# A change to a kernel

A Trainium2 kernel in raw Bass. Each change is traced through the code before it is run; then its result is given, and at the end why.

## The inputs

From the reference program:

~~~python
kernel_name = 'mk_gnn_ffn_d2_gnn_r16_5592f5'
~~~

The reference program's inputs, by name, type and shape:

~~~text
x: float32 [3125, 256]
src: int32 [103125]
dst: int32 [103125]
L0_gnn_W: float32 [4, 64, 256]
L0_gnn_att: float32 [4, 128]
L0_ffn_sW1: float32 [256, 256]
L0_ffn_sb1: float32 [256]
L0_ffn_sW2: float32 [256, 128]
L0_ffn_sb2: float32 [128]
L0_ffn_sW3: float32 [128, 256]
L0_ffn_sb3: float32 [256]
L0_ffn_eW1: float32 [4, 256, 128]
L0_ffn_eb1: float32 [4, 128]
L0_ffn_eW2: float32 [4, 128, 64]
L0_ffn_eb2: float32 [4, 64]
L0_ffn_eW3: float32 [4, 64, 256]
L0_ffn_eb3: float32 [4, 256]
L0_ffn_gW: float32 [256, 4]
L0_ffn_gb: float32 [4]
L1_gnn_W1: float32 [256, 256]
L1_gnn_b1: float32 [256]
L1_gnn_W2: float32 [256, 256]
L1_gnn_b2: float32 [256]
L1_gnn_a: float32 [1]
L1_ffn_attention_mask: float32 [8, 1, 1, 256]
L1_ffn_wr: float32 [256, 1]
L1_ffn_br: float32 [1]
L1_ffn_w1: float32 [256, 1024]
L1_ffn_b1: float32 [1024]
L1_ffn_w2: float32 [1024, 256]
L1_ffn_b2: float32 [256]
~~~

## The kernel

This version passes the check below. Parts that the changes do not touch are left out, as marked.

~~~python
import concourse.bass as bass
from concourse import mybir
from contextlib import ExitStack, contextmanager
FP32 = mybir.dt.float32
BF16 = mybir.dt.bfloat16
FP32R = mybir.dt.float32r
I32 = mybir.dt.int32
ALU = mybir.AluOpType
ACT = mybir.ActivationFunctionType
AXX = mybir.AxisListType.X
N = 3125
P = 125
T = N // P
U = 5
F = 256
KF = F // 128
HEADS = 4
DH = F // HEADS
# ... lines 19 to 35 left out
D1 = DH + 1
W3 = 3 * D1
# ... lines 38 to 41 left out
SPLIT = ((0, 112), (112, P))
# ... lines 43 to 48 left out
        def sb(name, shape, dt):
            return ctx.enter_context(nc.sbuf_tensor(name, shape, dt))
        def pb(name, shape, dt):
            return ctx.enter_context(nc.psum_tensor(name, shape, dt))
        def sem(name):
            sems.append(ctx.enter_context(nc.semaphore(name)))
            return sems[-1]
# ... lines 56 to 74 left out
def normalize_batch(v, X, H, MV, rstd, i, hready, t_ready, dve, first):
    for u in range(U):
        t = i * U + u
        if not first:
            dve.wait_ge(t_ready, 3 * (i - 1) + u // 2 + 1)
        v.tensor_scalar(H[:, u, :], X[:, bass.ds(t, 1), :].rearrange("p a f -> p (a f)"),
                        MV[:, bass.ds(t, 1), 0:1].rearrange("p a b -> p (a b)"),
                        rstd[:, bass.ds(t, 1)], ALU.subtract, ALU.mult).then_inc(hready, 1)
# ... lines 83 to 100 left out
def copy_transposed(act, a, ps_t, HT, t_ready, product_ready, ht_ready):
    def batch(i, first):
        for b, tiles in enumerate(BANKS):
            act.wait_ge(t_ready, 3 * i + b + 1)
            if not first:
                act.wait_ge(product_ready, 3 * (i - 1) + b + 1)
            n = len(tiles)
            a.activation(HT[:, :, tiles[0] * P:(tiles[0] + n) * P].rearrange("p q (u c) -> p u q c", c=P),
                         ps_t[:, b, 0:n * KF * P].rearrange("p (u q c) -> p u q c", u=n, c=P), ACT.Copy).then_inc(ht_ready, 1)
# ... lines 110 to 112 left out
def transpose_batch(pe, t_, k, H, ps_t, h_ready, ht_ready, t_ready, i, first):
    for b, tiles in enumerate(BANKS):
        if not first:
# ... lines 116 to 122 left out
def edges_and_projection_phase(k):
# ... lines 124 to 126 left out
    with scope(nc) as (sb, pb, sem):
# ... lines 128 to 204 left out
        with nc.Block() as block:
            @block.sync
            def _(sp):
                for lo_, hi_ in SPLIT:
                    sp.dma_start(dst_i[lo_:hi_, :], k.dst.rearrange("(p c) -> p c", p=P)[lo_:hi_]).then_inc(loaded, 16)
                    sp.dma_start(src_i[lo_:hi_, :], k.src.rearrange("(p c) -> p c", p=P)[lo_:hi_]).then_inc(loaded, 16)
                for lo_, hi_ in ((0, 112), (112, P - 1)):
                    sp.dma_start(nxt_i[lo_:hi_, :], k.dst[1:1 + (P - 1) * ROW].rearrange("(p c) -> p c", c=ROW)[lo_:hi_]).then_inc(loaded, 16)
                sp.dma_start(nxt_i[P - 1:P, 0:ROW - 1], k.dst[E - ROW + 1:E].rearrange("(p c) -> p c", p=1)).then_inc(loaded, 16)
                sp.dma_start(nxt_i[P - 1:P, ROW - 1:ROW], k.dst[E - 1:E].rearrange("(p c) -> p c", p=1)).then_inc(loaded, 16)
                for lo_, hi_ in SPLIT:
                    sp.dma_start(X[lo_:hi_, :, :], k.x.rearrange("(t p) f -> p t f", p=P)[lo_:hi_]).then_inc(x_loaded, 16)
                sp.dma_start(w_rows[:, :, :],
                             k.L0_gnn_W.rearrange("h o i -> (h o) i").rearrange("(q r) i -> r q i", r=128)).then_inc(w_loaded, 16)
                for j in range(2):
                    sp.dma_start(att_b[:, j, :, :],
                                 k.L0_gnn_att[:, j * DH:(j + 1) * DH].unsqueeze(0).to_broadcast([P, HEADS, DH])).then_inc(att_loaded, 16)
# ... lines 222 to 224 left out
                for lo_, hi_ in SPLIT:
                    sp.dma_start(flat[0:E].rearrange("(p c) -> p c", p=P)[lo_:hi_], key[lo_:hi_, :]).then_inc(key_stored, 16)
                sp.dma_start(flat[E:SROWS * SEG].rearrange("(p c) -> p c", p=1), pad[:, :]).then_inc(key_stored, 16)
                with sp.Fori(0, U) as i:
                    sp.wait_ge(zs_ready, i + 1)
                    for u in range(U):
                        for lo_, hi_ in SPLIT:
                            sp.dma_start(k.z_dram[:, bass.ds(i * U + u, 1), lo_:hi_, :].rearrange("h a p c -> p (a h) c"),
                                         z[lo_:hi_, u, :, :]).then_inc(zs_free, 16)
# ... lines 234 to 262 left out
            def _(dve):
# ... lines 264 to 287 left out
                dve.sem_inc(z_free, 3)
# ... lines 289 to 307 left out
                v.tensor_tensor(out=seg_f[:, :, :], in0=off[:, :, :], in1=base[:, :].unsqueeze(2).to_broadcast([P, U, NSEG]), op=ALU.add)
# ... lines 309 to 377 left out
            def _(act):
                act.sem_inc(zs_free, 32 * U)
                act.wait_ge(wt_psum, 1)
                a.activation(wT[:, :, :], ps_w[:, :, :], ACT.Copy)
# ... lines 382 to 387 left out
                a.activation(esT[:, :, :].rearrange("r j p -> r (j p)"), ps_t[0:HEADS * T, 0, 0:2 * P], ACT.Copy)
# ... lines 389 to 396 left out
                for q in range(KF):
                    for r in range(KF):
                        t_.transpose(ps_w[:, q, r * 128:(r + 1) * 128], w_rows[:, r, q * 128:(q + 1) * 128], k.ident[:, :])
                t_.drain().then_inc(wt_psum, 1)
                pe.wait_ge(wt_ready, 1)
                pe.wait_ge(seg_ready, 1)
                t_.transpose(ps_h[0:1, 0:P], span1[:, :], k.ident[0:P, 0:P])
                t_.drain().then_inc(span_psum, 1)
                def products(i):
                    for b, tiles in enumerate(BANKS):
                        pe.wait_ge(ht_ready, 3 * i + b + 1)
                        pe.wait_ge(z_free, 3 * i + b + 1)
                        for s, u in enumerate(tiles):
                            for q in range(KF):
                                last = t_.matmul(ps_z[0:P, b, s * F:(s + 1) * F], HT[:, q, u * P:(u + 1) * P], wT[:, q, :],
                                                 start=(q == 0), stop=(q == KF - 1))
                        last.then_inc(z_ready, 1)
                transpose_batch(pe, t_, k, H, ps_t, h_ready, ht_ready, t_ready, 0, True)
                with pe.Fori(1, U) as i:
                    transpose_batch(pe, t_, k, H, ps_t, h_ready, ht_ready, t_ready, i, False)
                    products(i - 1)
                products(U - 1)
                pe.wait_ge(es_done, 1)
                t_.transpose(ps_t[0:HEADS * T, 0, 0:P], k.es[:, :, :].rearrange("p t h -> p (t h)"), k.ident[0:P, 0:P])
                t_.transpose(ps_t[0:HEADS * T, 0, P:2 * P], k.ed[:, :, :].rearrange("p t h -> p (t h)"), k.ident[0:P, 0:P]).then_inc(esT_psum, 1)
                pe.wait_ge(ends_done, 1)
                t_.transpose(ps_w[0:2 * HEADS, 0, 0:P], ends[:, :, :].rearrange("p j h -> p (j h)"), k.ident[0:P, 0:P])
                t_.drain().then_inc(ends_psum, 1)
                pe.wait_ge(diag_done, 1)
                t_.matmul(ps_w[0:P, 0, 0:2 * HEADS], k.ones[0:2 * HEADS, 0:P], diag8[:, :], start=True, stop=True)
                t_.drain().then_inc(limits_psum, 1)
                pe.wait_ge(cut_ready, 1)
                pe.wait_ge(esT_done, 1)
                transpose_cuts(t_, k, rq, lo, ps_q, ps_l)
                t_.drain().then_inc(cut_psum, 1)
def cut_keys(nc, v, low, win, rel, rq_i, rq, lo):
    for j in range(U):
        v.scalar_tensor_tensor(out=rel[:, j, :], in0=low[:, j:j + 1].to_broadcast([P, WIN]), scalar=-float(G * N),
                               in1=win[:, j, :], op0=ALU.mult, op1=ALU.add)
    v.drain()
    v.tensor_scalar(rq_i[:, :, :], rel[:, :, :], 1.0 / P, 0.5 / P - 0.5, ALU.mult, ALU.add)
    v.drain()
    v.tensor_copy(rq[:, :, :], rq_i[:, :, :])
    v.drain()
    v.scalar_tensor_tensor(out=lo[:, :, :], in0=rq[:, :, :], scalar=-float(P), in1=rel[:, :, :], op0=ALU.mult, op1=ALU.add)
    v.drain()
    v.tensor_scalar(rq[:, :, :], rq[:, :, :], -1.0, float(P), ALU.max, ALU.min)
    v.drain()
def transpose_cuts(t_, k, rq, lo, ps_q, ps_l):
    for j in range(U):
        for c in range(2):
            n = 2 * j + c
            for cut, ps in ((rq, ps_q), (lo, ps_l)):
                t_.transpose(ps[:, n // 4, (n % 4) * P:(n % 4 + 1) * P], cut[:, j, c * 128:(c + 1) * 128], k.ident[0:P, 0:P])
def copy_cuts(v, k, ps_q, ps_l):
    for cut, ps in ((k.rowG, ps_q), (k.colG, ps_l)):
        for j in range(U):
            for c in range(2):
                n = 2 * j + c
                v.tensor_copy(cut[:, j * T:(j + 1) * T, :, c],
                              ps[:, n // 4, (n % 4) * P:(n % 4 + 1) * P].rearrange("p (b g) -> p b g", g=U))
    v.drain()
HB = [(0, 1, 2), (3, 4)]
PAIR = [0, 1, 2, 0, 1]
BACK = [2, 2, 5, 3, 3]
TQ = 4
TR_AFTER = [(0, 1), (2,), (3, 4), (5,), (6,)]
NTB = (T + TQ - 1) // TQ
def zparts(k):
    return k.arena[:, :].rearrange("p (t h e c d) -> p t h e c d", t=T, h=HEADS, e=2, c=3)
def count_phase(k):
    nc = k.nc
    v, a, t_ = nc.vector, nc.scalar, nc.tensor
    with scope(nc) as (sb, pb, sem):
        iota_rep = sb("iota_rep", [128, U, P, 2], BF16)
        hots = U * U * P * 2
        row_hot, col_hot = (k.x_mem[:, :, :].rearrange("p t f -> p (t f)").bitcast(BF16)[:, c * hots:(c + 1) * hots]
                            .rearrange("p (u g r c) -> p u g r c", u=U, g=U, c=2) for c in range(2))
        blk = sb("blk", [P, 2, T, QB], BF16)
        tr = sb("tr", [P, 2, N], BF16)
        u_dst = sb("u_dst", [P, T, HEADS], FP32)
# ... lines 478 to 484 stand in the diff
        ps_tr = pb("ps_tr", [128, 2, 512], FP32)
        hot_done, hist_done, blk_done = sem("hot_done"), sem("hist_done"), sem("blk_done")
# ... lines 487 to 492 stand in the diff
                for gg in range(U):
                    v.tensor_copy(iota_rep[:, gg, :, :], k.iota_row[:, :].unsqueeze(2).to_broadcast([128, P, 2]))
                v.drain()
                top_b = k.top[:, :].unsqueeze(1).to_broadcast([P, T, HEADS])
                v.tensor_tensor(out=src_exp[:, :, :, 0], in0=k.es[:, :, :], in1=top_b, op=ALU.subtract)
                v.tensor_tensor(out=u_dst[:, :, :], in0=k.ed[:, :, :], in1=top_b, op=ALU.add)
                v.tensor_scalar(k.es_mask[:, :, :], k.es[:, :, :], MASK_SCALE, None, ALU.mult)
                v.drain()
                v.tensor_scalar(src_exp[:, :, :, 1], src_exp[:, :, :, 0], 0.01, None, ALU.mult)
                v.tensor_scalar(k.dst_exp[:, :, :, 1], u_dst[:, :, :], 0.01, None, ALU.mult)
                v.drain()
                v.tensor_tensor(out=m_dst[:, :, :], in0=u_dst[:, :, :], in1=k.dst_exp[:, :, :, 1], op=ALU.max)
                v.drain()
# ... lines 506 to 515 stand in the diff
                                            .to_broadcast([128, U, P, 2]), op=ALU.is_equal).then_inc(hot_done, 1)
# ... lines 517 to 545 stand in the diff
                a.drain().then_inc(exps_done, 1)
                def hist_out(i, u):
                    act.wait_ge(hist_done, U * i + u + 1)
                    for b, groups in enumerate(HB):
                        n = len(groups) * G
                        last = a.activation(
                            blk[:, bass.ds((i // U) % 2, 1), :,
                                bass.ds((i % U) * P + u * G * U + groups[0] * G, n)].rearrange("p a t d -> p (a t) d"),
                            ps[0:P, PAIR[u], b, 0:n * T].rearrange("p (d t) -> p t d", t=T), ACT.Copy)
                    last.then_inc(blk_done, 1)
                def tr_out(i, banks):
                    for r in banks:
                        n = min(TQ, T - r * TQ)
# ... lines 559 to 573 stand in the diff
            def _(pe):
                def histogram(i, u):
                    pe.wait_ge(hot_done, 2 * (U * i + u + 1))
                    pe.wait_ge(blk_done, U * i + u + 1 - BACK[u] + U)
                    for b, groups in enumerate(HB):
                        for s, gg in enumerate(groups):
                            for c in range(2):
                                last = t_.matmul(ps[0:P, PAIR[u], b, s * P:(s + 1) * P],
                                                 col_hot[:, u, gg, :, c], row_hot[:, u, gg, :, c],
                                                 start=(c == 0), stop=(c == 1))
                    last.then_inc(hist_done, 1)
                def transposes(i, banks):
                    for r in banks:
                        pe.wait_ge(tr_done, NTB * i + r + 1 + (1 if r == 0 else 0))
                        for s in range(min(TQ, T - r * TQ)):
                            last = t_.matmul(ps_tr[0:P, r % 2, s * P:(s + 1) * P],
                                             blk[:, bass.ds((i // U) % 2, 1), r * TQ + s, bass.ds((i % U) * P, P)].rearrange("p a d -> p (a d)"),
                                             k.ident_bf[0:P, 0:P], start=True, stop=True)
                        last.then_inc(tr_psum, 1)
                for u in range(U):
                    histogram(0, u)
                with pe.Fori(1, T) as i:
                    for u in range(U):
                        histogram(i, u)
                        if u == 0:
                            pe.wait_ge(blk_done, U * i + U)
                        transposes(i - 1, TR_AFTER[u])
                pe.wait_ge(blk_done, U * T + U)
                transposes(T - 1, range(NTB))
            @block.sync
            def _(sp):
                sp.sem_inc(blk_stored, 64)
                sp.sem_inc(tr_stored, 64)
                sp.sem_inc(z_read, 1)
# ... lines 608 to 617 stand in the diff
                            sp.dma_start(k.countsT.rearrange("(t p) s -> t p s", p=P)[bass.ds(i, 1), lo_:hi_, :].rearrange("a p s -> (a p) s"),
                                         tr[lo_:hi_, bass.ds(i % 2, 1), :].rearrange("p a s -> p (a s)")).then_inc(tr_stored, 16)
                    sp.wait_ge(blk_stored, 32 * j + 64)
                    for lo_, hi_ in SPLIT:
                        sp.dma_start(k.counts[:, bass.ds(j * QB, QB)].rearrange("(t p) d -> p t d", p=P)[lo_:hi_],
                                     blk[lo_:hi_, bass.ds(j % 2, 1), :, :].rearrange("p a t d -> p (a t) d")).then_inc(blk_stored, 16)
                sp.wait_ge(blk_stored, 32 * U + 64)
                sp.wait_ge(tr_stored, 32 * T + 64)
def more_windows_phase(k, r):
    nc = k.nc
    v, t_, g = nc.vector, nc.tensor, nc.gpsimd
    with scope(nc) as (sb, pb, sem):
        low_i = sb("w_low_i", [P, U], I32)
        low = sb("w_low", [P, U], FP32)
        off_i = sb("w_off_i", [P, U, NSEG], I32)
        off = sb("w_off", [P, U, NSEG], FP32)
        seg_f = sb("w_seg_f", [P, U, NSEG], FP32)
        seg_i = sb("w_seg_i", [P, U, NSEG], I32)
        win = sb("w_win", [P, U, WIN], FP32)
        rel = sb("w_rel", [P, U, WIN], FP32)
        rq_i = sb("w_rq_i", [P, U, WIN], I32)
        rq = sb("w_rq", [P, U, WIN], FP32)
        lo = sb("w_lo", [P, U, WIN], FP32)
        ps_q = pb("w_ps_q", [128, 3, 512], FP32)
        ps_l = pb("w_ps_l", [128, 3, 512], FP32)
        consts, seg_ready, cut_ready, cut_psum = sem("w_consts"), sem("w_seg"), sem("w_cut"), sem("w_cut_psum")
        with nc.Block() as block:
            @block.gpsimd
            def _(pool):
                g.iota(low_i[:, :], pattern=[[P, U]], base=0, channel_multiplier=1)
                g.iota(off_i[:, :, :], pattern=[[0, U], [1, NSEG]], base=0, channel_multiplier=0)
                g.drain()
                g.tensor_copy(low[:, :], low_i[:, :])
                g.tensor_copy(off[:, :, :], off_i[:, :, :])
                g.drain().then_inc(consts, 1)
                pool.wait_ge(seg_ready, 1)
                for j in range(U):
                    for s in range(NSEG):
                        g.indirect_dma_start(out=win[:, j, s * SEG:(s + 1) * SEG], out_offset=None, in_=k.key_dram,
                                             in_offset=bass.IndirectOffsetOnAxis(ap=seg_i[:, j, s:s + 1], axis=0)).then_inc(k.more_in, 16)
            @block.vector
            def _(dve):
                dve.wait_ge(consts, 1)
                v.tensor_scalar(k.base[:, :], k.base[:, :], float(NSEG), None, ALU.add)
                v.drain()
                v.tensor_tensor(out=seg_f[:, :, :], in0=off[:, :, :], in1=k.base[:, :].unsqueeze(2).to_broadcast([P, U, NSEG]), op=ALU.add)
                v.drain()
                v.tensor_scalar(seg_i[:, :, :], seg_f[:, :, :], float(SROWS - 1), None, ALU.min)
                v.drain().then_inc(seg_ready, 1)
                dve.wait_ge(k.more_in, 16 * U * NSEG * r)
                cut_keys(nc, v, low, win, rel, rq_i, rq, lo)
                v.nop().then_inc(cut_ready, 1)
                dve.wait_ge(cut_psum, 1)
                copy_cuts(v, k, ps_q, ps_l)
            @block.tensor
            def _(pe):
                pe.wait_ge(cut_ready, 1)
                transpose_cuts(t_, k, rq, lo, ps_q, ps_l)
                t_.drain().then_inc(cut_psum, 1)
def clear_low_phase(k):
    nc = k.nc
    with scope(nc) as (sb, pb, sem):
        zero = sb("zero_rows", [P, N], BF16)
        zero_set, cleared = sem("zero_set"), sem("cleared")
        with nc.Block() as block:
            @block.vector
            def _(dve):
                nc.vector.memset(zero[:, :], 0.0)
                nc.vector.drain().then_inc(zero_set, 1)
            @block.sync
            def _(sp):
                sp.wait_ge(zero_set, 1)
                with sp.Fori(0, T) as t:
                    sp.dma_start(k.counts_low[bass.ds(t * P, P), :], zero[:, :]).then_inc(cleared, 16)
                sp.wait_ge(cleared, 16 * T)
def more_counts_phase(k):
    nc = k.nc
    v, t_ = nc.vector, nc.tensor
    with scope(nc) as (sb, pb, sem):
        iota_rep = sb("m_iota", [128, U, P, 2], BF16)
# ... lines 698 to 706 left out
        with nc.Block() as block:
            @block.sync
            def _(sp):
                sp.sem_inc(stored, 32)
# ... lines 711 to 719 left out
            def _(dve):
                for gg in range(U):
                    v.tensor_copy(iota_rep[:, gg, :, :], k.iota_row[:, :].unsqueeze(2).to_broadcast([128, P, 2]))
                v.drain()
                with dve.Fori(0, T) as i:
                    for u in range(U):
                        for cut, hot in ((k.rowG, row_hot), (k.colG, col_hot)):
                            v.tensor_tensor(out=hot[:, :, :, :], in0=iota_rep[:, :, :, :],
                                            in1=cut[:, bass.ds(i * U + u, 1), :, :].rearrange("q a g c -> q (a g) c").unsqueeze(2)
                                            .to_broadcast([128, U, P, 2]), op=ALU.is_equal)
# ... lines 730 to 737 left out
                    for part in (high, low):
                        v.tensor_tensor(out=acc[:, :, :], in0=acc[:, :, :], in1=part[:, :, :], op=ALU.add)
# ... lines 740 to 742 left out
                    v.tensor_tensor(out=low[:, :, :], in0=acc[:, :, :], in1=high[:, :, :], op=ALU.subtract)
# ... lines 744 to 755 left out
def transpose_counts_phase(k, name, counts, countsT, with_max):
    nc = k.nc
    v, t_ = nc.vector, nc.tensor
    with scope(nc) as (sb, pb, sem):
# ... lines 760 to 768 left out
        with nc.Block() as block:
            @block.sync
            def _(sp):
                sp.sem_inc(stored, 16)
                if with_max:
                    for h in range(HEADS):
                        sp.dma_start(es_row[:, h, :].rearrange("q (t p) -> q t p", p=P),
                                     k.es_dram[:, h, :].unsqueeze(0).to_broadcast([P, T, P])).then_inc(es_loaded, 16)
# ... lines 777 to 791 left out
            def _(dve):
                if with_max:
                    dve.wait_ge(es_loaded, 16 * HEADS)
                with dve.Fori(0, T) as i:
# ... lines 796 to 800 left out
                    if with_max:
                        v.tensor_scalar(absent[:, :], tr[:, :], 0.0, -BIG, ALU.is_equal, ALU.mult)
                        v.drain()
                        for h in range(HEADS):
                            v.tensor_tensor_reduce(out=junk[:, :], in0=es_row[:, h, :], in1=absent[:, :], scale=1.0,
# ... lines 806 to 814 left out
def gat_attend_phase(k, name, planes):
# ... lines 816 to 821 left out
    with scope(nc) as (sb, pb, sem):
# ... lines 823 to 829 left out
        zt = sb(name + "z_tile", [P, RC, D1], FP32)
        e1 = sb(name + "exp_full", [P, R1, N], FP32)
        e2 = sb(name + "exp_slope", [P, R2, N], FP32)
        sums = k.arena[0:D1, 8 * N:10 * N].bitcast(FP32)
# ... lines 834 to 843 left out
        with nc.Block() as block:
            @block.sync
            def _(sp):
# ... lines 847 to 850 left out
                with sp.Fori(0, HEADS) as h:
                    sp.wait_ge(exp_done, 2 * TT * h + 2)
                    for j in range(2):
                        sp.dma_start(row_b[:, bass.ds(h % 2, 1), j, :].rearrange("p a n -> p (a n)"),
                                     k.rows_dram[j, bass.ds(h, 1)].rearrange("a t p -> a (t p)").to_broadcast([P, N])).then_inc(row_in, 16)
                    for t in range(TT):
                        sp.wait_ge(pv_done, TT * h + t + 1 - last_use(t, RC, TT) + TT)
                        sp.dma_start(cnt[:, t % RC, :], planes[t // T][(t % T) * P:(t % T + 1) * P, :]).then_inc(cz_in[t % RC], 16)
                        sp.dma_start(zt[:, t % RC, :], k.z_dram[bass.ds(h, 1), t % T].rearrange("a p c -> (a p) c")).then_inc(cz_in[t % RC], 16)
            @block.vector
            def _(dve):
# ... lines 862 to 871 left out
                v.tensor_tensor(out=rows[:, 0, :, :].rearrange("p h t -> p t h"), in0=k.ed[:, :, :], in1=ec[:, :, :], op=ALU.subtract)
                v.scalar_tensor_tensor(out=rows[:, 1, :, :].rearrange("p h t -> p t h"), in0=k.ed[:, :, :], scalar=0.01,
                                       in1=ec[:, :, :], op0=ALU.mult, op1=ALU.subtract)
                v.drain().then_inc(rows_ready, 1)
                def back(h, r):
                    n = min(7, T - 7 * r)
                    dve.wait_ge(back_psum, NR * h + r + 2)
                    v.tensor_copy(k.acc[:, bass.ds(h, 1), 7 * r:7 * r + n, :].rearrange("p a t c -> p (a t c)"),
                                  ps_t[0:P, 0:n * D1]).then_inc(back_out, 1)
                def head(h, first):
                    for t in range(TT):
# ... lines 883 to 888 left out
                        if not first and t >= 3 and (t - 3) % 2 == 0 and (t - 3) // 2 < NR:
# ... lines 890 to 896 left out
            def _(act):
                act.sem_inc(exp_done, 2 * TT + 2)
                act.sem_inc(e2_free, TT)
                act.sem_inc(pv_done, TT)
                act.sem_inc(head_out, NC)
                act.sem_inc(back_psum, 1)
                act.wait_ge(rows_psum, 1)
                a.activation(rowsT[:, :, :], ps[0:HEADS * T, 0:2, 0:P], ACT.Copy)
                a.drain().then_inc(rowsT_ready, 1)
                def head_sums(h):
                    for c in range(NC):
# ... lines 908 to 911 left out
                        a.activation(sums[:, 512 * c:512 * c + n], ps[0:D1, c, 0:n], ACT.Copy).then_inc(head_out, 1)
                def head(h, first):
                    if not first:
                        a.drain()
                    a.activation(es_now[:, 0, :], k.es[:, :, bass.ds(h, 1)].rearrange("p t a -> p (t a)"), ACT.Copy)
                    a.activation(es_now[:, 1, :], k.es[:, :, bass.ds(h, 1)].rearrange("p t a -> p (t a)"), ACT.Copy, scale=0.01)
                    a.drain()
                    act.wait_ge(row_in, 32 * (h + 1))
                    act.sem_inc(act_passed, 1)
                    for t in range(TT):
                        if t == 2 and not first:
                            head_sums(h - 1)
                        act.wait_ge(pv_done, TT * h + t + 1 - last_use(t, R1, TT) + TT)
                        act.sem_inc(act_passed, 1)
# ... lines 926 to 928 left out
                        act.sem_inc(act_passed, 1)
# ... lines 930 to 936 left out
            def _(pe):
# ... lines 938 to 941 left out
                def back(h, r):
# ... lines 943 to 945 left out
                    for s in range(min(7, T - 7 * r)):
                        t = 7 * r + s
                        last = t_.transpose(ps_t[0:P, s * D1:(s + 1) * D1], sums[:, t * P:(t + 1) * P], k.ident[0:D1, 0:D1])
                    last.then_inc(back_psum, 1)
                def head(h, first):
                    for t in range(TT):
                        pe.wait_ge(w_done, TT * h + t + 1)
                        if first and t == 0:
                            pe.wait_ge(rowsT_ready, 1)
                        for c in range(NC):
# ... lines 956 to 958 left out
                            last = t_.matmul(ps[0:D1, c, 0:n], zt[:, t % RC, :], e1[:, t % R1, 512 * c:512 * c + n],
                                             start=(t == 0), stop=(t == TT - 1))
                        last.then_inc(pv_done, 1)
                        if not first and t >= 2 and t % 2 == 0 and (t - 2) // 2 < NR:
# ... lines 963 to 968 left out
def gat_finish_phase(k):
    nc = k.nc
    v = nc.vector
    with scope(nc) as (sb, pb, sem):
# ... lines 973 to 976 left out
        with nc.Block() as block:
# ... lines 978 to 981 left out
            def _(dve):
# ... lines 983 to 986 left out
                for h in range(HEADS):
                    v.tensor_tensor(out=k.acc[:, h, :, 0:DH], in0=k.acc[:, h, :, 0:DH],
                                    in1=den[:, h, :].unsqueeze(2).to_broadcast([P, T, DH]), op=ALU.mult)
# ... lines 990 to 996 left out
def gat_separable_phase(k):
# ... lines 998 to 1004 left out
    with scope(nc) as (sb, pb, sem):
# ... lines 1006 to 1008 left out
        sums = sb("set_sums", [P, U, 2, 3, D1], FP32)
        tot = sb("set_tot", [P, U, 2, D1], FP32)
        dst_now = sb("dst_now", [P, U, 2], FP32)
        num = sb("set_num", [P, U, D1], FP32)
# ... lines 1013 to 1027 left out
        with nc.Block() as block:
            @block.sync
            def _(sp):
                sp.sem_inc(pv_done, U * R)
                sp.sem_inc(shared_copied, len(SHARED))
                sp.sem_inc(own_copied, 2 * len(OWN))
                sp.sem_inc(combined, 1)
                sp.sem_inc(kinds_done, T)
                sp.sem_inc(ed_in, 32)
                def load(j):
                    sp.wait_ge(ed_in, 32 * HEADS * j + 32)
                    for h in range(HEADS):
                        for lo_, hi_ in SPLIT:
                            sp.dma_start(ed_b[lo_:hi_, bass.ds(j % 2, 1), h, :].rearrange("q a (t p) -> q (a t) p", p=P),
                                         k.ed_dram[bass.ds(j * U, U), h, :].unsqueeze(0).to_broadcast([hi_ - lo_, U, P])).then_inc(ed_in, 16)
                    for i in range(U):
                        sp.wait_ge(kinds_done, HEADS * T * j + (i + 1) * U)
                        for lo_, hi_ in SPLIT:
                            sp.dma_start(cnt[lo_:hi_, i * U:(i + 1) * U, :],
                                         k.counts.rearrange("(t p) d -> p t d", p=P)[lo_:hi_, i * U:(i + 1) * U, bass.ds(j * QB, QB)]).then_inc(cnt_in[i], 16)
                load(0)
                for lo_, hi_ in SPLIT:
                    sp.dma_start(k.X[lo_:hi_, :, :], k.x.rearrange("(t p) f -> p t f", p=P)[lo_:hi_]).then_inc(x_in, 16)
# ... lines 1051 to 1053 left out
            def _(act):
                def masks(j, h, i):
                    q = HEADS * j + h
                    for chunk in CHUNKS:
                        whole = i in (1, 2)
                        act.wait_ge(pv_done, U * (T * q + U * i + (U if whole else chunk[-1] + 1)))
                        act.sem_inc(act_passed, 1)
                        for s in chunk:
                            a.activation(kinds[:, slot(h, i, s), 0, :], ed_b[:, bass.ds(j % 2, 1), h, :].rearrange("p a d -> p (a d)"),
                                         ACT.Relu, scale=MASK_SCALE, bias=k.es_mask[:, U * i + s, h:h + 1]).then_inc(mask_done, 1)
                def copies(q, half):
                    act.wait_ge(combined, q + 1)
                    for u in SHARED:
                        act.wait_ge(pv_done, U * T * q + U * U * (U - 1) + LAST[u] + U * R)
                        a.activation(sums[:, u, :, :, :].rearrange("p e c d -> p (e c d)"), ps[0:P, BANK[half][u], 0:2 * W3],
                                     ACT.Copy).then_inc(shared_copied, 1)
                def block_masks(j, first):
                    act.wait_ge(ed_in, 32 * HEADS * (j + 1) + 32)
                    act.sem_inc(act_passed, 1)
                    for h in range(HEADS):
                        for i in range(U):
                            masks(j, h, i)
                            if i == 0 and not (first and h == 0):
# ... lines 1077 to 1082 left out
            def _(dve):
                def block_kinds(j, first):
                    for h in range(HEADS):
                        q = HEADS * j + h
                        for i in range(U):
                            if h == 0:
                                dve.wait_ge(cnt_in[i], 32 * (j + 1))
                            if i == 3 and not (first and h == 0):
                                reciprocals(q - 1)
                            if i == 4 and h == 1 and not first:
                                stats(j - 1)
                            if i == 1 and not (first and h == 0):
                                copies(q - 1, (h - 1) % 2)
                            for chunk in CHUNKS:
# ... lines 1097 to 1101 left out
                                v.tensor_tensor(out=kinds[:, lo:lo + n, 1, :], in0=tiles, in1=kinds[:, lo:lo + n, 0, :],
                                                op=ALU.subtract).then_inc(kinds_done, n)
# ... lines 1104 to 1109 left out
                def reciprocals(q):
                    dve.wait_ge(num_done, q + 1)
                    v.tensor_scalar(den[:, :, :], num[:, :, DH:D1], 1e-16, None, ALU.max)
# ... lines 1113 to 1125 left out
            def _(pe):
                parts = zparts(k)
# ... lines 1128 to 1151 left out
            def _(pool):
                pool.wait_ge(x_in, 32)
                with pool.Fori(0, U) as j:
                    with pool.Fori(0, HEADS) as h:
# ... lines 1156 to 1162 left out
                        g.tensor_tensor(out=tot[:, :, :, :], in0=tot[:, :, :, :],
                                        in1=dst_now[:, :, :].unsqueeze(3).to_broadcast([P, U, 2, D1]), op=ALU.mult)
# ... lines 1165 to 1168 left out
                        g.tensor_tensor(out=num[:, :, 0:DH], in0=num[:, :, 0:DH], in1=den[:, :, :].to_broadcast([P, U, DH]), op=ALU.mult)
# ... lines 1170 to 1180 left out
def moe_phase(k):
# ... lines 1182 to 1188 left out
    with scope(nc) as (sb, pb, sem):
# ... lines 1190 to 1229 left out
        with nc.Block() as block:
            @block.sync
            def _(sp):
# ... lines 1233 to 1239 left out
                rest = [
# ... lines 1241 to 1248 left out
                    (gb[:, :], wr["L0_ffn_gb"].unsqueeze(0).to_broadcast([P, EX])),
                ]
                for e in range(EX):
                    rest.append((b1[:, e:e + 1], column(wr["L0_ffn_eb1"][e])))
                    rest.append((b2e[:, e:e + 1], column(wr["L0_ffn_eb2"][e])))
                for b in range(2):
                    rest.append((b1[:, EX + b:EX + b + 1], column(wr["L0_ffn_sb1"][b * 128:(b + 1) * 128])))
                for dst, src in rest:
                    sp.dma_start(dst, src).then_inc(w_in, 16)
                k.moe_loads = 2 * KF + len(rest)
            @block.vector
            def _(dve):
# ... lines 1261 to 1268 left out
                def bc(s):
                    return s[:, :].unsqueeze(2).to_broadcast([P, U, EX])
# ... lines 1271 to 1281 left out
                def gates(i):
                    dve.wait_ge(lg_psum, i + 1)
                    v.tensor_tensor(out=lg[:, :, :], in0=ps_t[0:P, 2, 256:256 + U * EX].rearrange("p (u e) -> p u e", e=EX),
                                    in1=gb[:, :].unsqueeze(1).to_broadcast([P, U, EX]), op=ALU.add)
# ... lines 1286 to 1288 left out
                    v.tensor_tensor(out=lg[:, :, :], in0=lg[:, :, :], in1=bc(g1), op=ALU.subtract)
# ... lines 1290 to 1302 left out
                    v.tensor_tensor(out=g3[:, :], in0=g1[:, :], in1=g3[:, :], op=ALU.subtract)
# ... lines 1304 to 1340 left out
            def _(act):
                act.sem_inc(f_out, 2)
# ... lines 1343 to 1345 left out
                def copies(i):
                    for b, tiles in enumerate(BANKS):
                        act.wait_ge(t_ready, 3 * i + b + 1)
                        n = len(tiles)
                        a.activation(HT[:, :, tiles[0] * P:(tiles[0] + n) * P].rearrange("p q (u c) -> p u q c", c=P),
                                     ps_t[:, b, 0:n * KF * P].rearrange("p (u q c) -> p u q c", u=n, c=P), ACT.Copy).then_inc(ht_ready, 1)
                def layers(i):
# ... lines 1353 to 1373 left out
                    a.activation(gT[:, 0:4 * P], ps_t[0:EX + 1, 0, 0:4 * P], ACT.Copy)
                    a.activation(gT[:, 4 * P:QB], ps_t[0:EX + 1, 1, 0:P], ACT.Copy)
# ... lines 1376 to 1383 left out
            def _(pe):
                def transposes(i, first):
                    for b, tiles in enumerate(BANKS):
                        if not first and b == 0:
# ... lines 1388 to 1439 left out
                pe.sem_inc(o_out, 3)
# ... lines 1441 to 1450 left out
def convolutions_phase(k, name, counts, countsT):
# ... lines 1452 to 1460 left out
    with scope(nc) as (sb, pb, sem):
# ... lines 1462 to 1468 left out
        full = sb(name + "full", [P, U, F], FP32)
# ... lines 1470 to 1491 left out
        with nc.Block() as block:
# ... lines 1493 to 1508 left out
            def _(pool):
                for j in range(2):
                    pool.dma_start(W[:, j, :, :], k.args[f"L1_gnn_W{j + 1}"].rearrange("(q i) o -> i q o", i=128)).then_inc(w_in, 16)
                    pool.dma_start(bias[:, j, :], k.args[f"L1_gnn_b{j + 1}"].unsqueeze(0).to_broadcast([P, F])).then_inc(b_in, 16)
                pool.dma_start(slope[:, :], k.args["L1_gnn_a"].unsqueeze(0).to_broadcast([P, 1])).then_inc(b_in, 16)
# ... lines 1514 to 1561 left out
            def _(dve):
# ... lines 1563 to 1566 left out
                dve.sem_inc(z_free, 3)
                dve.sem_inc(c_out, U)
                def split(n, i):
                    v.tensor_scalar(tmp[:, :, :].bitcast(I32), full[:, :, :].bitcast(I32), HI_MASK, None, ALU.bitwise_and)
                    v.drain().then_inc(top_done, 1)
                    v.tensor_tensor(out=ROWS[(n + 1) % 2][:, bass.ds(i * U, U), FD:X2], in0=full[:, :, :], in1=tmp[:, :, :],
                                    op=ALU.subtract).then_inc(lo_done, 1)
                    v.drain()
                def means_out(n, i):
# ... lines 1576 to 1590 left out
                    for kk in range(U):
                        if n % 2 == 0:
                            v.tensor_scalar(tmp[:, kk, :], raw[:, kk, 0:F], inv[:, kk:kk + 1], None, ALU.mult)
                        else:
                            v.scalar_tensor_tensor(out=full[:, kk, :], in0=raw[:, kk, 0:F], scalar=inv[:, kk:kk + 1], in1=bias[:, n // 2, :],
# ... lines 1596 to 1599 left out
                def products_out(n, i):
                    for b, tiles in enumerate(BANKS):
                        dve.wait_ge(z_ready, 3 * (U * (n // 2) + i) + b + 1)
                        m = len(tiles)
                        v.tensor_copy(full[:, tiles[0]:tiles[0] + m, :].rearrange("p u f -> p (u f)"), ps_w[0:P, b, 0:m * F])
                        v.drain().then_inc(z_free, 1)
                    split(n, i)
                def layernorm(out, i):
                    for u in range(U):
                        t = i * U + u
                        v.tensor_scalar(out[:, u, :], row_of(X, t), k.MV[:, bass.ds(t, 1), 0:1].rearrange("p a b -> p (a b)"),
                                        rstd[:, bass.ds(t, 1)], ALU.subtract, ALU.mult)
                    v.drain()
                def rows_out(n, i):
                    rows = bass.ds(i * U, U)
                    if n == 3:
                        layernorm(tmp, i)
                        v.tensor_tensor(out=full[:, :, :], in0=full[:, :, :], in1=tmp[:, :, :], op=ALU.add)
                        v.drain()
                    v.tensor_scalar(tmp[:, :, :], full[:, :, :], 0.0, slope[:, 0:1], ALU.min, ALU.mult)
                    v.drain()
                    v.scalar_tensor_tensor(out=full[:, :, :], in0=full[:, :, :], scalar=0.0, in1=tmp[:, :, :], op0=ALU.max, op1=ALU.add)
                    v.drain()
                    if n == 3:
                        v.tensor_tensor(out=X[:, rows, :], in0=X[:, rows, :], in1=full[:, :, :], op=ALU.add)
# ... lines 1625 to 1631 left out
                layernorm(full, 0)
                split(-1, 0)
                with dve.Fori(1, U) as i:
                    layernorm(full, i)
# ... lines 1636 to 1647 left out
            def _(act):
# ... lines 1649 to 1651 left out
                act.sem_inc(wide_done, RB * U)
                act.sem_inc(wide_used, RF)
                def hi(n, i):
                    act.wait_ge(top_done, U * (n + 1) + i + 1)
                    a.activation(ROWS[(n + 1) % 2][:, bass.ds(i * U, U), 0:F], tmp[:, :, :], ACT.Copy).then_inc(hi_done, 1)
                def means_in(c, i):
                    for b, tiles in enumerate(BANKS):
                        act.wait_ge(t_ready, 3 * (U * c + i) + b + 1)
                        m = len(tiles)
                        a.activation(meansT[:, :, tiles[0] * P:(tiles[0] + m) * P].rearrange("p q (u c) -> p u q c", c=P),
                                     ps_w[:, b, 0:m * KF * P].rearrange("p (u q c) -> p u q c", u=m, c=P), ACT.Copy).then_inc(ht_ready, 1)
                def widen(n, i, before):
                    q = U * n + i
                    for s in range(NS):
                        for w in range(U):
# ... lines 1667 to 1672 left out
                            a.activation(wide[:, t % RF, :], ring[:, bass.ds((i * NS + (NS * U * n + s)) % RB, 1), w, :]
                                         .rearrange("p a d -> p (a d)"), ACT.Copy).then_inc(wide_done, 1)
# ... lines 1675 to 1684 left out
def ffn_phase(k):
# ... lines 1686 to 1691 left out
    with scope(nc) as (sb, pb, sem):
# ... lines 1693 to 1712 left out
        before = sb("f_before", [P, P], FP32)
# ... lines 1714 to 1726 left out
        with nc.Block() as block:
            @block.sync
            def _(sp):
                sp.dma_start(wr_b[:, :], wr["L1_ffn_wr"].rearrange("f a -> a f").to_broadcast([P, F])).then_inc(s_in, 16)
                sp.dma_start(br_b[:, :], wr["L1_ffn_br"].unsqueeze(0).to_broadcast([P, 1])).then_inc(s_in, 16)
                sp.dma_start(b2[:, :], wr["L1_ffn_b2"].unsqueeze(0).to_broadcast([P, F])).then_inc(s_in, 16)
# ... lines 1733 to 1736 left out
                for lo_, hi_ in SPLIT:
                    sp.dma_start(w_row[lo_:hi_, :], k.wt_dram.rearrange("(a t) p -> a (t p)", a=1).to_broadcast([hi_ - lo_, N])).then_inc(row_in, 16)
                for i in range(U):
                    sp.wait_ge(out_ready, i + 1)
                    for lo_, hi_ in SPLIT:
                        sp.dma_start(k.out.rearrange("(t p) f -> p t f", p=P)[lo_:hi_, i * U:(i + 1) * U, :],
                                     R[lo_:hi_, i * U:(i + 1) * U, :]).then_inc(out_stored, 16)
# ... lines 1744 to 1750 left out
            def _(dve):
# ... lines 1752 to 1759 left out
                with dve.Fori(0, U) as i:
                    for u in range(U):
                        t = i * U + u
                        v.tensor_scalar(prod[:, u, :], row_of(X, t), MV[:, bass.ds(t, 1), 0:1].rearrange("p a b -> p (a b)"),
                                        rstd[:, bass.ds(t, 1)], ALU.subtract, ALU.mult)
                    v.drain()
                    v.tensor_tensor(out=prod[:, :, :], in0=prod[:, :, :], in1=wr_b[:, :].unsqueeze(1).to_broadcast([P, U, F]), op=ALU.mult)
# ... lines 1767 to 1772 left out
                with dve.Fori(0, U) as i:
                    for u in range(U):
                        t = i * U + u
                        v.tensor_scalar(prod[:, u, :], row_of(X, t), MV[:, bass.ds(t, 1), 0:1].rearrange("p a b -> p (a b)"),
                                        rstd[:, bass.ds(t, 1)], ALU.subtract, ALU.mult)
# ... lines 1778 to 1804 left out
                with dve.Fori(0, U) as i:
                    rows = bass.ds(i * U, U)
                    dve.wait_ge(y_done, 3 * (i + 1))
                    v.tensor_tensor(out=Y[:, rows, :], in0=Y[:, rows, :], in1=b2[:, :].unsqueeze(1).to_broadcast([P, U, F]), op=ALU.add)
# ... lines 1809 to 1815 left out
            def _(act):
                act.sem_inc(f_out, 2)
# ... lines 1818 to 1820 left out
                def copies(i):
                    for b, tiles in enumerate(BANKS):
                        act.wait_ge(t_ready, 3 * i + b + 1)
                        n = len(tiles)
                        a.activation(HT[:, :, tiles[0] * P:(tiles[0] + n) * P].rearrange("p q (u c) -> p u q c", c=P),
                                     ps_t[:, b, 0:n * KF * P].rearrange("p (u q c) -> p u q c", u=n, c=P), ACT.Copy).then_inc(ht_ready, 1)
# ... lines 1827 to 1833 left out
                def results(i):
                    for b, tiles in enumerate(BANKS):
                        act.wait_ge(o_done, 3 * i + b + 1)
                        n = len(tiles)
                        a.activation(Y[:, bass.ds(i * U + tiles[0], n), :].rearrange("p t f -> p (t f)"), ps_o[0:P, b, 0:n * F], ACT.Copy)
# ... lines 1839 to 1844 left out
                a.activation(wtT[:, :], ps_t[0:T, 0, 0:P], ACT.Copy)
# ... lines 1846 to 1853 left out
            def _(pe):
# ... lines 1855 to 1865 left out
                def results(i, first):
                    pe.wait_ge(f_out, I1 * (i + 1) + 2)
                    for b, tiles in enumerate(BANKS):
                        if not first:
# ... lines 1870 to 1893 left out
def program(nc, **args):
# ... lines 1895 to 1901 left out
    k.z_dram = dram("z_dram", [HEADS, T, P, DH + 1], FP32)
# ... lines 1903 to 1981 left out
~~~

## The check

Each version is built for the chip and then run in the instruction-level simulator with its race detector on. The run must end, and the outputs must be finite and agree with the reference within bounds. A version can fail by a data race, a semaphore race, a deadlock, NaN or inf, wrong values, a read of memory that it has not written, or a refusal by the build. The simulator fills memory that was never written with NaN and refuses most reads of bytes that still belong to an earlier tile.

## Change 1, to the kernel above

~~~diff
--- before.py
+++ after.py
@@ -478,7 +478,6 @@
         m_dst = sb("m_dst", [P, T, HEADS], FP32)
         src_exp = sb("src_exp", [P, T, HEADS, 2], FP32)
         z = sb("z_tile_in", [P, HEADS, D1], FP32)
-        ex = sb("src_exp_now", [P, HEADS, 2], FP32)
         full = sb("z_full", [P, HEADS, 2, D1], FP32)
         rest = sb("z_rest", [P, HEADS, 2, D1], FP32)
         ps = pb("ps_hist", [128, 3, 2, 512], FP32)
@@ -487,6 +486,9 @@
         tr_psum, tr_done = sem("tr_psum"), sem("tr_done")
         blk_stored, tr_stored = sem("blk_stored"), sem("tr_stored")
         terms_done, exps_done, z_in, z_read = sem("terms_done"), sem("exps_done"), sem("z_in"), sem("z_read")
+        scaled, first_done, rest_done, second_done = sem("z_scaled"), sem("z_first"), sem("z_rest_done"), sem("z_second")
+        def zpart(t, c):
+            return zparts(k)[:, bass.ds(t, 1), :, :, c, :].rearrange("p a h e d -> p (a h) e d")
         with nc.Block() as block:
             @block.vector
             def _(dve):
@@ -506,10 +508,34 @@
                 v.tensor_tensor(out=k.dst_exp[:, :, :, 0], in0=u_dst[:, :, :], in1=m_dst[:, :, :], op=ALU.subtract)
                 v.tensor_tensor(out=k.dst_exp[:, :, :, 1], in0=k.dst_exp[:, :, :, 1], in1=m_dst[:, :, :], op=ALU.subtract)
                 v.drain().then_inc(terms_done, 1)
+                def scale(t):
+                    dve.wait_ge(z_in, 32 * (t + 1))
+                    dve.wait_ge(first_done, t + 1)
+                    v.tensor_tensor(out=full[:, :, :, :], in0=z[:, :, :].unsqueeze(2)
+                                    .to_broadcast([P, HEADS, 2, D1]),
+                                    in1=src_exp[:, bass.ds(t, 1), :, :].rearrange("p a h e -> p (a h) e").unsqueeze(3)
+                                    .to_broadcast([P, HEADS, 2, D1]), op=ALU.mult).then_inc(scaled, 1)
+                    v.drain().then_inc(z_read, 1)
+                def without_first(t):
+                    dve.wait_ge(first_done, t + 2)
+                    v.tensor_tensor(out=rest[:, :, :, :], in0=full[:, :, :, :], in1=zpart(t, 0), op=ALU.subtract)
+                    v.drain().then_inc(rest_done, 1)
+                def third(t):
+                    dve.wait_ge(second_done, t + 1)
+                    v.tensor_tensor(out=zpart(t, 2), in0=rest[:, :, :, :], in1=zpart(t, 1), op=ALU.subtract)
+                    v.drain()
                 def hots(i, first):
                     for u in range(U):
                         if not first:
                             dve.wait_ge(hist_done, U * (i - 1) + u + 1)
+                        if u == 1:
+                            if first:
+                                dve.wait_ge(exps_done, 1)
+                            scale(i)
+                        if u == 3 and not first:
+                            third(i - 1)
+                        if u == 4:
+                            without_first(i)
                         for cut, hot in ((k.rowG, row_hot), (k.colG, col_hot)):
                             v.tensor_tensor(out=hot[:, u, :, :, :], in0=iota_rep[:, :, :, :],
                                             in1=cut[:, bass.ds(i * U + u, 1), :, :].rearrange("q a g c -> q (a g) c").unsqueeze(2)
@@ -517,29 +543,19 @@
                 hots(0, True)
                 with dve.Fori(1, T) as i:
                     hots(i, False)
+                third(T - 1)
             @block.gpsimd
             def _(pool):
-                g = nc.gpsimd
-                pool.wait_ge(exps_done, 1)
                 with pool.Fori(0, T) as t:
-                    g.tensor_copy(ex[:, :, :], src_exp[:, bass.ds(t, 1), :, :].rearrange("p a h e -> p (a h) e"))
-                    g.drain()
-                    pool.wait_ge(z_in, 32 * (t + 1))
-                    part = [zparts(k)[:, bass.ds(t, 1), :, :, c, :].rearrange("p a h e c -> p (a h) e c") for c in range(3)]
-                    for e in range(2):
-                        factor = ex[:, :, e:e + 1].to_broadcast([P, HEADS, D1])
-                        g.tensor_tensor(out=full[:, :, e, :], in0=z[:, :, :], in1=factor, op=ALU.mult)
-                        g.tensor_tensor(out=part[0][:, :, e, :], in0=z[:, :, :], in1=factor, op=ALU.mult)
-                    g.drain().then_inc(z_read, 1)
-                    g.tensor_tensor(out=rest[:, :, :, :], in0=full[:, :, :, :], in1=part[0], op=ALU.subtract)
-                    g.tensor_tensor(out=part[1], in0=full[:, :, :, :], in1=part[0], op=ALU.subtract)
-                    g.drain()
-                    g.tensor_tensor(out=part[2], in0=rest[:, :, :, :], in1=part[1], op=ALU.subtract)
-                    g.drain()
+                    pool.wait_ge(z_read, t + 1)
+                    for lo_, hi_ in SPLIT:
+                        pool.dma_start(z[lo_:hi_, :, :],
+                                       k.z_dram[:, bass.ds(t, 1), lo_:hi_, :].rearrange("h a p c -> p (a h) c")).then_inc(z_in, 16)
             @block.scalar
             def _(act):
                 act.sem_inc(tr_done, 2)
                 act.sem_inc(blk_done, U)
+                act.sem_inc(first_done, 1)
                 act.wait_ge(terms_done, 1)
                 a.activation(src_exp[:, :, :, :], src_exp[:, :, :, :], ACT.Exp)
                 a.activation(k.dst_exp[:, :, :, :], k.dst_exp[:, :, :, :], ACT.Exp)
@@ -559,15 +575,28 @@
                         act.wait_ge(tr_psum, NTB * i + r + 1)
                         a.activation(tr[:, bass.ds(i % 2, 1), r * TQ * P:(r * TQ + n) * P].rearrange("p a c -> p (a c)"),
                                      ps_tr[0:P, r % 2, 0:n * P], ACT.Copy).then_inc(tr_done, 1)
+                def first_part(t):
+                    act.wait_ge(scaled, t + 1)
+                    a.activation(zpart(t, 0), full[:, :, :, :], ACT.Copy).then_inc(first_done, 1)
+                def second_part(t):
+                    act.wait_ge(rest_done, t + 1)
+                    a.activation(zpart(t, 1), rest[:, :, :, :], ACT.Copy).then_inc(second_done, 1)
                 act.wait_ge(blk_stored, 32)
                 for u in range(U):
                     hist_out(0, u)
+                    if u == 1:
+                        first_part(0)
                 with act.Fori(1, T) as i:
                     act.wait_ge(blk_stored, 32 * (i // U + 1))
                     act.wait_ge(tr_stored, 32 * i)
                     for u in range(U):
                         hist_out(i, u)
+                        if u == 0:
+                            second_part(i - 1)
+                        if u == 1:
+                            first_part(i)
                         tr_out(i - 1, TR_AFTER[u])
+                second_part(T - 1)
                 act.wait_ge(tr_stored, 32 * T)
                 tr_out(T - 1, range(NTB))
             @block.tensor
@@ -608,10 +637,6 @@
                 with sp.Fori(0, U) as j:
                     with sp.Fori(0, U) as w:
                         i = j * U + w
-                        sp.wait_ge(z_read, i + 1)
-                        for lo_, hi_ in SPLIT:
-                            sp.dma_start(z[lo_:hi_, :, :],
-                                         k.z_dram[:, bass.ds(i, 1), lo_:hi_, :].rearrange("h a p c -> p (a h) c")).then_inc(z_in, 16)
                         sp.wait_ge(tr_done, NTB * (i + 1) + 2)
                         sp.wait_ge(tr_stored, 32 * i + 64)
                         for lo_, hi_ in SPLIT:
~~~

### Trace

1. Hunks in order.
 - `ex` goes from SBUF.
 - Semaphores `scaled`, `first_done`, `rest_done`, `second_done` and helper `zpart(t, c)` appear. `zpart` is a view of `k.arena`.
 - The Vector block gains `scale`, `without_first` and `third`, called inside `hots` at u = 1, 4 and 3, plus `third(T - 1)` after the loop. They touch `z`, `full`, `rest`, `src_exp` and the arena.
 - The GpSimd block loses its arithmetic and the `exps_done` wait, and gains the two `z` loads with `z_in`.
 - The Scalar block gains `sem_inc(first_done, 1)`, `first_part` and `second_part`.
 - The sync block loses the `z` loads and their `z_read` wait, but keeps `sp.sem_inc(z_read, 1)`.

2. Removed names. Is `ex` or `g` still used? The new GpSimd body uses only `pool`, `z` and `k.z_dram`, and the other printed bodies of this phase do not name `ex`. SBUF use falls, so no space sum is needed.

3. Operand shapes of `scale`. `full` is [125, 4, 2, 65]. `z` [125, 4, 65] is broadcast over e with step 0. `src_exp` at tile t is [125, 4, 2], broadcast over d. That is three free dims at most. The retained comparison into `hot[:, u, :, :, :]` has the same count, with an in1 of 5 × 125 (step 0) × 2, so the form is one the builder takes. All operands start at partition 0, so the two-quadrant hazard on the Vector engine does not arise.

4. Shapes of `zpart`. Per t it is [125, 1, 4, 2, 65], folded to [125, 4, 2, 65] with h step 390 and e step 195. This matches `full` and `rest`. The arena holds 25·4·2·3·65 = 39000 elements in this view, and t = 24 stays inside that. All memory is SBUF, so ScalarE and VectorE may read and write it.

5. The `z` load. Does the first load have a starter? `pool.wait_ge(z_read, t + 1)` needs 1 at t = 0, and `sp.sem_inc(z_read, 1)` gives it. Could a Vector increment meet that wait instead? No: the first Vector increment comes after `dve.wait_ge(z_in, 32)`, which needs this very load. At t = 1 the value 2 needs both. At t = 24 the value 25 needs SP's one and 24 drains.

6. `z_in`: two DMAs of 16 each per trip, the next pair issued only after `z_read` has moved. The wait `32 * (t + 1)` therefore sees complete loads only, which fits the Trainium skill's DMA page: only the full increment says the data landed. The increment of `z_read` sits on the drain after the multiply, so the read of `z` is finished before it is overwritten. The sides are [112, 4, 65] and [13, 4, 65] on both ends, with no cast. Issuing from GpSimd is allowed for a plain copy.

7. `src_exp` read by Vector. Scalar rewrites it in place with Exp. At the first trip `dve.wait_ge(exps_done, 1)` precedes `scale(0)`, and the increment is on `a.drain()` after both Exps. Later trips follow on the same queue. Closed.

8. `full`. Written by `scale(t)`; read by Scalar `first_part(t)` after `scaled` ≥ t + 1, an increment attached to the multiply itself. It is read again on Vector by `without_first(t)`, with `v.drain()` between. Overwrite: `scale(1)` waits `first_done` ≥ 2, which is the initial 1 plus `first_part(0)`; the Vector read in `without_first(0)` ended with a drain. At t = 24 it waits 25, meaning 24 copies. Ordered.

9. `zpart(t, 0)` is read by `without_first(t)` after `first_done` ≥ t + 2: at t = 0 that is 2, the initial 1 plus the copy. Could the early `act.sem_inc` and the copy swap roles? The copy waits on `scaled`, which waits on `first_done` ≥ 1, and that only the sem_inc can supply.

10. `rest`. Does `without_first(t)` overwrite it while Scalar still reads? It has no wait on `second_done` of its own. But in trip i, u = 3 runs `third(i - 1)`, which waits `second_done` ≥ i, so `second_part(i - 1)` is complete; `third` then drains before u = 4 reaches `without_first(i)`. At i = 0 there is no earlier reader. The missing wait is supplied one step earlier on the same queue.

11. `third(t)` reads `zpart(t, 1)` after `second_done` ≥ t + 1 and `rest` after its drain in `without_first`. It writes plane 2, which nobody else here touches. Plane 1 is written by Scalar after `rest_done`, posted on a drain.

12. Deadlock, trip 0. Vector: hot 0, `scale(0)`, hots 1, 2, 3, then waits `first_done` ≥ 2. Scalar must pass `hist_out(0, 0)` and `hist_out(0, 1)`, needing `hist_done` 2. PE needs `hot_done` 2 and 4, already posted, and `blk_done` 4 and 5, met by the initial 5. Then `first_part(0)` runs and Vector goes on to hot 4.

13. Trip 1. Vector at u = 3 waits `second_done` ≥ 1. Scalar runs it after `hist_out(1, 0)`, which needs `hist_done` 6. PE needs `hot_done` 12, posted at u = 0 of this trip, and `blk_done` 9, posted by trip 0 copies. At u = 4 Vector waits `first_done` ≥ 3; Scalar must first do `tr_out(0, (0, 1))` and `hist_out(1, 1)`. PE's transposes need `blk_done` 10 and `tr_done` 2, both met, and `histogram(1, 1)` needs `hot_done` 14, posted at u = 1. No cycle.

14. Middle trip, i = 10. Scalar waits `blk_stored` ≥ 96, so SP's block store j = 0, which follows `tr_done` for tile 4, posted by Scalar in trip 5. `tr_stored` ≥ 320 means 8 tiles stored, through tile 7, copied in trip 8. SP no longer waits on `z_read`.

15. Last trip. `without_first(24)` posts `rest_done` 25; Scalar's trailing `second_part(24)` waits 25; Vector's `third(24)` waits `second_done` 25. Scalar reaches it after hist_out(24, 4) and `tr_out(23, (6,))`, which depend on hots already posted. The final planes are all complete behind Vector's last drain and waits.

16. Values. `full` = z·exp; plane 0 is its narrowed copy, `rest` = full − plane 0, plane 1 is the narrowed `rest`, plane 2 is rest − plane 1. The old code formed the same three terms. Every element of all three planes is written for t = 0 to 24.

17. Weighing. No printed line leaves an access unordered or a wait unmet. The riskiest new access is the overwrite of `rest` by `without_first(t)` against Scalar's read of it, closed by `dve.wait_ge(second_done, t + 1)` inside `third(i - 1)` at u = 3. A small doubt stays over the loop-indexed loads now issued from GpSimd. The forecast is a pass.

Verdict before the run: it passes the check (chance of passing: 90 in 100).

### Result

The version passed the check. It also gave the right result on a Trainium2 chip.

## Why change 1 passed

A near version failed with a semaphore race:

~~~text
SemaphoreRace: DVE (I-1059) waits for semaphore $145 z_in >= 32, which can be met by Pool (I-1234) (incremented it to 16), Pool (I-1245) (incremented it to 32) and also by Pool (I-1234) (incremented it to 48), Pool (I-1245) (incremented it to 64): on hardware the wait may pass after either.
~~~

From that version to this one:

~~~diff
--- before.py
+++ after.py
@@ -478,5 +478,5 @@
         m_dst = sb("m_dst", [P, T, HEADS], FP32)
         src_exp = sb("src_exp", [P, T, HEADS, 2], FP32)
-        z = sb("z_tile_in", [P, 2, HEADS, D1], FP32)
+        z = sb("z_tile_in", [P, HEADS, D1], FP32)
         full = sb("z_full", [P, HEADS, 2, D1], FP32)
         rest = sb("z_rest", [P, HEADS, 2, D1], FP32)
@@ -512,5 +512,5 @@
                     dve.wait_ge(z_in, 32 * (t + 1))
                     dve.wait_ge(first_done, t + 1)
-                    v.tensor_tensor(out=full[:, :, :, :], in0=z[:, bass.ds(t % 2, 1), :, :].rearrange("p a h d -> p (a h) d").unsqueeze(2)
+                    v.tensor_tensor(out=full[:, :, :, :], in0=z[:, :, :].unsqueeze(2)
                                     .to_broadcast([P, HEADS, 2, D1]),
                                     in1=src_exp[:, bass.ds(t, 1), :, :].rearrange("p a h e -> p (a h) e").unsqueeze(3)
@@ -550,5 +550,5 @@
                     pool.wait_ge(z_read, t + 1)
                     for lo_, hi_ in SPLIT:
-                        pool.dma_start(z[lo_:hi_, bass.ds(t % 2, 1), :, :].rearrange("p a h d -> p (a h) d"),
+                        pool.dma_start(z[lo_:hi_, :, :],
                                        k.z_dram[:, bass.ds(t, 1), lo_:hi_, :].rearrange("h a p c -> p (a h) c")).then_inc(z_in, 16)
             @block.scalar
@@ -634,5 +634,5 @@
                 sp.sem_inc(blk_stored, 64)
                 sp.sem_inc(tr_stored, 64)
-                sp.sem_inc(z_read, 2)
+                sp.sem_inc(z_read, 1)
                 with sp.Fori(0, U) as j:
                     with sp.Fori(0, U) as w:
~~~

The easiest place to break was `z_in`, which counts every `z` load on one semaphore. `sp.sem_inc(z_read, 1)` keeps it right: load t waits `z_read >= t + 1`, so load 1 is not issued until `v.drain().then_inc(z_read, 1)` follows `scale(0)`, which itself waited `z_in >= 32`. Only one pair of DMAs is ever in flight, so 32 can only mean load 0. The same wait protects the single `z` buffer from being overwritten early.

The near version gave `z_read` a start of 2 and two `z` slots chosen by `t % 2`. The slots kept the bytes apart, but loads 0 and 1 could both be in flight on `z_in`. The message shows it: the Vector wait for 32 can be met by I-1234 and I-1245 counting to 16 and 32, or by the same two counting to 48 and 64.

The rule comes from the message and from the Trainium skill's DMA page: two DMAs in flight that share a semaphore can fill each other's count. The near version on a chip: not run.

The trace in hindsight. Steps 5 and 6 decided it: the start value 1 serves only load 0, and the next pair is issued "only after `z_read` has moved", so `z_in` counts complete loads. That is the very point where the near version fails. Step 17 names the overwrite of `rest` as the riskiest access instead; that risk is real and is closed by `third(i - 1)`, but no run shown removes that wait. The result settles the doubt left in step 17 over the loop-indexed loads issued from GpSimd.

To carry over. When loads in a loop share one completion semaphore, check how many the starting credit lets into flight; a second buffer slot separates the bytes, but while two loads are in flight with nothing ordering them, the shared count still cannot tell which load landed.
